# A change to a kernel

A Trainium2 kernel in raw Bass. Each change is traced through the code before it is run; then its result is given, and at the end why.

## The inputs

From the reference program:

~~~python
kernel_name = 'mk_adaln_d1_jaxref_r8_37ece9'
~~~

The reference program's inputs, by name, type and shape:

~~~text
L0_attn_x: float32 [8, 256, 128]
L0_attn_wq: float32 [128, 8, 128]
L0_attn_wk: float32 [128, 8, 128]
L0_attn_wv: float32 [128, 8, 128]
L0_attn_wo: float32 [8, 128, 128]
L0_ffn_Wqkv: float32 [6, 128, 3072]
L0_ffn_q_scale: float32 [6, 64]
L0_ffn_k_scale: float32 [6, 64]
L0_ffn_Wo: float32 [6, 1024, 128]
L0_ffn_ln_g: float32 [6, 128]
L0_ffn_ln_b: float32 [6, 128]
L0_ffn_W1: float32 [6, 128, 682]
L0_ffn_b1: float32 [6, 682]
L0_ffn_W2: float32 [6, 341, 128]
L0_ffn_b2: float32 [6, 128]
L0_c: float32 [8, 128]
L0_wmod: float32 [128, 768]
~~~

## The kernel

This version passes the check below. Parts that the changes do not touch are left out, as marked.

~~~python
from contextlib import ExitStack
import numpy as np
import concourse.bass as bass
from concourse import mybir
F32 = mybir.dt.float32
BF16 = mybir.dt.bfloat16
F32R = mybir.dt.float32r
ACT = mybir.ActivationFunctionType
ALU = mybir.AluOpType
AX = mybir.AxisListType
P = 128
B, T, M = 8, 256, 128
NT = T // P
CH = 512
INNER = 1024
GROUPS = INNER // CH
DEPTH, HB, DB, WIN = 6, 16, 64, 32
NW = T // WIN
# ... lines 19 to 38 left out
TURNP_BANK = [[4, 3, 3, 1], [3, 6, 5, 1]]
# ... lines 40 to 45 left out
class Tally:
    def __init__(self, sem, per, credit=0, step=1):
        self.sem, self.per, self.credit, self.step = sem, per, credit, step
    def at(self, it, k=0):
        return it * (self.per * self.step) + (self.credit + (k + 1) * self.step)
def build(nc, x, wq, wk, wv, wo, Wqkv, q_scale, k_scale, Wo, ln_g, ln_b, W1, b1, W2, b2, c, wmod,
          eye_in, masks_in, ropeA_in, ropeB_in, out):
    with ExitStack() as ctx:
        def sb(name, shape, dt=F32):
            return ctx.enter_context(nc.sbuf_tensor(name, shape, dt))
        def ev(name, per, credit=0, step=1):
            e = Tally(ctx.enter_context(nc.semaphore(name)), per, credit, step)
            events.append(e)
            return e
        events = []
        eye = sb("eye", [P, 3, P])
        ident, down, wrap = (eye[:, n, :] for n in range(3))
# ... lines 63 to 65 left out
        x0 = part(0, 2048, "p (n m) -> p n m", m=M)
        woA = part(2048, 1024, "p (h m) -> p h m", m=M)
        ropeA = part(3072, 512, "p (t n d) -> p t n d", t=NT, n=2)
        wm = early[:, 3584:4352]
        ptA = part(4352, 768, "p (s n) -> p s n", s=2)
        ln1 = part(5120, 256, "p (t m) -> p t m", m=M)
        ln = part(5376, 256, "p (t m) -> p t m", m=M)
        ident16 = sb("ident16", [P, P], BF16)
        maskA = sb("maskA", [P, 3 * P], BF16)
        maskB = sb("maskB", [P, CH], BF16)
        ropeB = sb("ropeB", [P, NT, 4, DB])
        rope = sb("rope", [P, NT, 4, DB])
        qks = sb("qks", [P, 4, DB])
        wqkvA = sb("wqkvA", [P, 3, INNER])
        wqkvB = wqkvA
        w_high = sb("w_high", [P, 3, INNER], F32R)
        w_low = sb("w_low", [P, 3, INNER], F32R)
        woB = sb("woB", [P, PAIRS, M])
        w1 = sb("w1", [P, 2 * F])
        w2 = sb("w2", [P, 3, M])
        b1c = sb("b1c", [P, 2, len(FCH)])
        b2b = sb("b2b", [P, 1, M])
        lng = sb("lng", [P, 1])
        lnb = sb("lnb", [P, 1])
        x1 = sb("x1", [P, B * NT, M])
        xr = sb("xr", [P, B * NT, M])
        gb = sb("gb", [P, B, M])
        cr = sb("cr", [B, M])
        cT = sb("cT", [P, 4, B])
        s1T = sb("s1T", [P, B, 2])
        s1 = sb("s1", [P, 2])
        stat = sb("stat", [P, NT, 6])
        mv = sb("mv", [P, NT, 2])
        rstd = sb("rstd", [P, NT])
        st1 = sb("st1", [P, NT, 6])
        mv1 = sb("mv1", [P, NT, 2])
        rstd1 = sb("rstd1", [P, NT])
        n1 = sb("n1", [P, NT])
        n2 = sb("n2", [P, NT])
        nt = sb("nt", [P, 2, 64])
        neg_half = sb("neg_half", [P, FT])
        xcur = sb("xcur", [P, NT, M])
        xsh = sb("xsh", [P, 2, T], F32R)
        xsl = sb("xsl", [P, 2, T], F32R)
        sq = sb("sq", [P, 2, CH])
        ra = sb("ra", [P, QK, CH])
        rb = sb("rb", [P, 2, CH])
        mod = ra[:, 2, :].rearrange("p (n m) -> p n m", m=M)
        gate, ga = (ra[:, 3, n * 2 * M:(n + 1) * 2 * M].rearrange("p (n m) -> p n m", m=M) for n in range(2))
        yo = ra[:, 4, 0:T].rearrange("p (t m) -> p t m", m=M)
        hT = ra[:, 4, T:2 * T]
        cb = ra[:, 5, 0:P]
        qn = sb("qn", [P, 4, CH])
        ss = sb("ss", [P, QK, 8])
        sx = sb("sx", [P, 64])
        rs = sb("rs", [P, 2, 64])
        v = [sb(f"v{g}", [P, NT, CH]) for g in range(GROUPS)]
        vs = [sb(f"vs{g}", [P, NT, CH]) for g in range(GROUPS)]
        qd = [sb(f"qd{g}", [P, 4, NW, 2 * WIN]) for g in range(GROUPS)]
        kT = [sb(f"kT{g}", [P, 4, WIN + T]) for g in range(GROUPS)]
        qT = [a[:, :, :, :].rearrange("p h w q -> p (h w q)")[:, 0:4 * T].rearrange("p (h t) -> p h t", h=4)
              for a in qd]
        dif = sb("dif", [P, 2, CH])
        mask_f = dif
        pr = sb("pr", [P, 2, CH])
        mx = sb("mx", [P, 2, 8])
        sm = sb("sm", [P, 2, 8])
        rl = sb("rl", [P, 2, 8])
        pt = sb("pt", [P, 2, 4, 2, 2, 2 * WIN])
        oT = [sb("oT", [P, PAIRS, T]), part(0, 2048, "p (k t) -> p k t", t=T)]
        fst = sb("fst", [P, FT, 6])
        fmv = sb("fmv", [P, FT, 2])
        frs = sb("frs", [P, FT])
        fnt = sb("fnt", [P, FT])
        fx = sb("fx", [P, FT, M])
        fln = part(2048, 512, "p (t m) -> p t m", m=M)
        xnT = early[:, 2560:3072]
        gel = part(3072, 1024, "p (n k) -> p n k", n=2)
        gT = part(4096, 1536, "p (n k) -> p n k", n=3)
        def bank(name):
            return ctx.enter_context(nc.psum_tensor(name, [P, CH], F32))
        pQ = [bank("pQ0"), bank("pQ1")]
        pT = bank("pT")
        pS = [bank("pS0"), bank("pS1")]
        pP = bank("pP")
        pO = bank("pO")
# ... lines 152 to 158 stand in the diff
        a_cT = ev("a_cT", 1)
        a_e = ev("a_e", 1)
        a_si = ev("a_si", 3)
        a_mt = ev("a_mt", 1)
        a_m1 = ev("a_m1", 1)
        a_st = ev("a_st", 2)
        a_r1 = ev("a_r1", ROOT)
        a_ln = ev("a_ln", 1)
        a_hT = ev("a_hT", 1, 1)
        a_hc = ev("a_hc", 1, 1)
        a_pj = ev("a_pj", NCH, NCH)
        a_ev = ev("a_ev", GROUPS * NT, 2)
        a_ab = ev("a_ab", QK, 2)
        a_qn = ev("a_qn", QK, 2)
        a_tr = ev("a_tr", QK, 4)
        a_tc = ev("a_tc", QK, 1)
        a_S = ev("a_S", HA, HA)
        a_mx = ev("a_mx", HA)
        a_nm = ev("a_nm", HA)
        a_ex = ev("a_ex", HA, 2)
        a_rl = ev("a_rl", HA)
        a_pn = ev("a_pn", HA)
        a_pt = ev("a_pt", HA, 2)
        a_pc = ev("a_pc", HA, 1)
        a_pv = ev("a_pv", HA, HA)
        a_oc = ev("a_oc", HA, 2)
        a_wo = ev("a_wo", 1, 1)
        a_cb = ev("a_cb", 1)
        a_mo = ev("a_mo", 1, 1)
        a_mc = ev("a_mc", 1, 1)
        a_g = ev("a_g", 6)
        a_y = ev("a_y", 2, 2)
        a_s2 = ev("a_s2", 2)
        a_r2 = ev("a_r2", ROOT)
        a_l2 = ev("a_l2", 1)
        a_x = ev("a_x", 2, 2)
        e_wq = ev("e_wq", 1, step=16 * 3)
        e_qk = ev("e_qk", 1, step=16 * 6)
        e_wo = ev("e_wo", 1, step=16)
        e_ln = ev("e_ln", 1, step=16 * 3)
        e_w1 = ev("e_w1", 1, step=16)
        e_b1 = ev("e_b1", 1, step=16 * 6)
        e_w2 = ev("e_w2", 1, step=16 * 3)
        b_z = ev("b_z", 1)
        b_rp = ev("b_rp", 1, 1)
        b_wh = ev("b_wh", 3 * GROUPS)
        b_wl = ev("b_wl", GROUPS)
        def past(name, per):
            return ev(name, per, per * 2 * (LAG + 1))
        b_xc = past("b_xc", 1)
        b_xt = past("b_xt", 1)
        b_xh = past("b_xh", 1)
        b_xs = past("b_xs", 1)
        b_pj = past("b_pj", NCH)
        b_ev = past("b_ev", GROUPS * NT)
        b_sq = past("b_sq", QK)
        b_ss = past("b_ss", QK)
        b_rs = past("b_rs", NORM)
        b_ab = past("b_ab", QK)
        b_ad = past("b_ad", QK)
        b_qn = past("b_qn", QK)
        b_tr = past("b_tr", QK)
        b_tc = past("b_tc", QK)
        b_vs = [ev(f"b_vs{g}", 1, step=16 * 2) for g in range(GROUPS)]
        b_S = past("b_S", UNITS)
        b_mx = past("b_mx", UNITS)
        b_sub = past("b_sub", UNITS)
        b_ex = past("b_ex", UNITS)
        b_sm = past("b_sm", UNITS)
        b_rl = past("b_rl", UNITS)
        b_pn = past("b_pn", UNITS)
        b_pt = past("b_pt", UNITS)
        b_pc = past("b_pc", UNITS)
        b_pv = past("b_pv", PAIRS)
        b_oc = past("b_oc", UNITS)
        b_wo = past("b_wo", 1)
        b_wx = past("b_wx", 1)
        f_sh = past("f_sh", 1)
        f_xa = past("f_xa", 1)
        f_xs = past("f_xs", 1)
# ... lines 239 to 251 left out
        o_out = ev("o_out", FP, step=16)
        block = ctx.enter_context(nc.Block())
        def barrier(e, n):
            e.drain().then_inc(e_bar.sem, 1)
            e.wait_ge(e_bar.sem, (n + 1) * 4)
            e.sem_inc(e_hold.sem, 1)
        def inverse_root(e, root, it, y, var, tmp):
            e.sem_inc(e_hold.sem, 1)
# ... lines 260 to 262 left out
        def moments(e, seen, it, stats, mv_, tiles_):
            e.sem_inc(e_hold.sem, 1)
            for t, x_ in enumerate(tiles_):
# ... lines 266 to 268 left out
            e.sem_inc(e_hold.sem, 1)
# ... lines 270 to 284 left out
        def norm1_stats(e, it, b):
            moments(e, a_st, it, st1, mv1, tiles2(x0, b))
# ... lines 287 to 289 left out
        def norm1(e, it, b):
            e.wait_ge(a_r1.sem, a_r1.at(it, ROOT - 1))
            e.wait_ge(a_hT.sem, a_hT.at(it, -1))
            for t, x_ in enumerate(tiles2(x0, b)):
                i = e.tensor_scalar(ln1[:, t, :], x_, mv1[:, t, 0:1], rstd1[:, t:t + 1], ALU.subtract, ALU.mult)
            i.then_inc(a_ln.sem, 1)
        def norm1_turn(e, it, first=False):
# ... lines 297 to 299 left out
            for t in range(NT):
                i = e.transpose(pM[:, t * P:(t + 1) * P], ln1[:, t, :], ident)
            i.then_inc(a_hT.sem, 1)
        def pick1(e, it, b):
            e.wait_ge(a_hc.sem, a_hc.at(it, -1))
            e.sem_inc(e_hold.sem, 1)
# ... lines 306 to 312 left out
        def proj_a(e, it, c_):
# ... lines 314 to 317 left out
            e.matmul(pQ[c_ % 2][:, :], hT[:, t * P:(t + 1) * P], wqkvA[:, kind, g * CH:(g + 1) * CH],
# ... lines 319 to 324 left out
        def rotate_a(e, it, j):
# ... lines 326 to 330 left out
            cos, sin = (ropeA[:, t:t + 1, n, :].rearrange("p o (s d) -> p o s d", s=2).to_broadcast(shape)
# ... lines 332 to 340 left out
        def turn_a(e, it, j):
# ... lines 342 to 345 left out
            for h in range(4):
                i = e.transpose(pT[:, h * P:(h + 1) * P], qn[:, j % 4, h * P:(h + 1) * P], ident)
            i.then_inc(a_tr.sem, 1)
        def turn_copy_a(e, it, j):
# ... lines 350 to 353 left out
            dst = kT[g][:, :, WIN + t * P:WIN + (t + 1) * P] if isk else qT[g][:, :, t * P:(t + 1) * P]
            e.copy(dst, pT[:, :].rearrange("p (h q) -> p h q", h=4)).then_inc(a_tc.sem, 1)
        spans = ((0, P), (P, 3 * P))
        def scores_a(e, it, h):
# ... lines 358 to 360 left out
            e.matmul(pS[s][:, 0:3 * P], ident16[:, :], maskA[:, :], start=True, stop=False,
                     skip_group_check=True)
            for t, (lo, hi) in enumerate(spans):
# ... lines 364 to 367 left out
        def max_a(e, it, h):
# ... lines 369 to 371 left out
            for t, (lo, hi) in enumerate(spans):
# ... lines 373 to 376 left out
        def exponent_a(e, it, h):
# ... lines 378 to 380 left out
            for t, (lo, hi) in enumerate(spans):
# ... lines 382 to 384 left out
        def soft_norm_a(e, it, h):
# ... lines 386 to 389 left out
            for t, (lo, hi) in enumerate(spans):
                i = e.tensor_scalar(pr[:, s, lo:hi], pr[:, s, lo:hi], rl[:, s, t:t + 1], None, ALU.mult)
            i.then_inc(a_pn.sem, 1)
        def turn_p_a(e, it, h):
            e.wait_ge(a_pn.sem, a_pn.at(it, h))
            e.wait_ge(a_pc.sem, a_pc.at(it, h - 1))
            for n in range(3):
                i = e.transpose(pP[:, n * P:(n + 1) * P], pr[:, h % 2, n * P:(n + 1) * P], ident)
# ... lines 398 to 402 left out
        def values_a(e, it, h, shared=None):
# ... lines 404 to 419 left out
        def spread(e, it, b):
            e.wait_ge(a_mo.sem, a_mo.at(it, -1))
            e.sem_inc(e_hold.sem, 1)
            e.tensor_copy(cb[:, :], cT[:, 3, bass.ds(b, 1)].to_broadcast([P, P])).then_inc(a_cb.sem, 1)
        def modulation(e, it, turned):
            e.wait_ge(a_cb.sem, a_cb.at(it))
            e.wait_ge(a_tc.sem, a_tc.at(*turned))
            e.matmul(pT[:, :], cb[:, :], wm[:, 2 * M:6 * M], start=True, stop=True).then_inc(a_mo.sem, 1)
# ... lines 428 to 445 left out
        def out_a(e, it):
            e.wait_ge(a_oc.sem, a_oc.at(it, HA - 1))
            for t in range(NT):
                for h in range(HA):
                    i = e.matmul(pO[:, t * M:(t + 1) * M], oT[0][:, h, t * P:(t + 1) * P], woA[:, h, :],
                                 start=(h == 0), stop=(h == HA - 1))
            i.then_inc(a_wo.sem, 1)
        def residual_a(e, it, b):
# ... lines 454 to 458 left out
            e.tensor_tensor(x1[:, bass.ds(b * NT, NT), :], x0[:, bass.ds(b * NT, NT), :], yo[:, :, :], ALU.add)\
# ... lines 460 to 465 left out
        def norm2(e, it, b):
            e.wait_ge(a_r2.sem, a_r2.at(it, ROOT - 1))
            e.wait_ge(a_x.sem, a_x.at(it, -2))
            for t, x_ in enumerate(tiles2(x1, b)):
                i = e.tensor_scalar(ln[:, t, :], x_, mv[:, t, 0:1], rstd[:, t:t + 1], ALU.subtract, ALU.mult)
            i.then_inc(a_l2.sem, 1)
        def modulate2(e, it, b):
# ... lines 473 to 478 left out
            e.sem_inc(e_hold.sem, 1)
            e.tensor_tensor(xr[:, bass.ds(b * NT, NT), :], ln[:, :, :], mod[:, 1:2, :].to_broadcast([P, NT, M]),
                            ALU.add).then_inc(a_x.sem, 1)
        def slot_a_pe(e, it, g, F, K, L, nxt=False):
# ... lines 483 to 534 left out
            if L:
                copy_p_a(e, il, hl)
            if K:
                turn_copy_a(e, ib, jb + 1)
            if L:
                copy_o_a(e, il, hl)
            if K:
                turn_copy_a(e, ib, jb + 2)
            if F:
                move_v_a(e, it, c0 + 2)
            if K:
                turn_copy_a(e, ib, jb + 3)
                exponent_a(e, ib, h0)
            if L and g == 1:
                modulation_copy(e, il)
            if K:
                exponent_a(e, ib, h0 + 1)
                copy_p_a(e, ib, h0)
                exponent_a(e, ib, h0 + 2)
                copy_p_a(e, ib, h0 + 1)
                copy_o_a(e, ib, h0)
                exponent_a(e, ib, h0 + 3)
                copy_p_a(e, ib, h0 + 2)
                copy_o_a(e, ib, h0 + 1)
            if F:
                move_v_a(e, it, c0 + 5)
            if K:
                copy_o_a(e, ib, h0 + 2)
        def slot_a_dve(e, it, b, g, F, K, L, nxt=False):
            ib, gb_ = (it, g - 1) if g else (it - 1, GROUPS - 1)
            il, j0, h0 = it - 1, 4 * g, 4 * gb_
            ahead, behind = F and nxt and g == 0, L and g == 1
            if F:
                rotate_a(e, it, j0)
            if ahead:
                norm1_stats(e, it + 1, b + 1)
            if F:
                rotate_a(e, it, j0 + 1)
            if K:
                max_a(e, ib, h0)
            if F:
                rotate_a(e, it, j0 + 2)
            if K:
                max_a(e, ib, h0 + 1)
                soft_norm_a(e, ib, h0)
            if behind:
                gates(e, il, b - 1)
                residual_a(e, il, b - 1)
            if K:
                soft_norm_a(e, ib, h0 + 1)
                max_a(e, ib, h0 + 2)
            if F:
                rotate_a(e, it, j0 + 3)
            if K:
                max_a(e, ib, h0 + 3)
                soft_norm_a(e, ib, h0 + 2)
            if ahead:
                norm1(e, it + 1, b + 1)
            if behind:
                norm2(e, il, b - 1)
            if K:
                soft_norm_a(e, ib, h0 + 3)
            if F and g == 1 and nxt:
                modulate1(e, it + 1)
        def slot_a_pool(e, it, b, g, F, L, nxt=False):
            il, j0 = it - 1, 4 * g
            if L and g == 1:
                spread(e, il, b - 1)
            if F:
                add_a(e, it, j0)
                add_a(e, it, j0 + 1)
            if F and g == 0 and nxt:
                norm1_root(e, it + 1)
            if F and g == 1 and nxt:
                pick1(e, it + 1, b + 1)
            if L and g == 1:
                norm2_root(e, il)
                modulate2(e, il, b - 1)
            if F:
                add_a(e, it, j0 + 2)
# ... lines 615 to 622 stand in the diff
            slot_a_pe(e, B - 1, 0, True, True, True)
            slot_a_pe(e, B - 1, 1, True, True, True)
            slot_a_pe(e, B, 0, False, True, True)
            slot_a_pe(e, B, 1, False, False, True)
        def part_a_act(e):
            slot_a_act(e, 0, 0, True, False, False)
            slot_a_act(e, 0, 1, True, True, False)
            with e.Fori(1, B - 1) as b:
                slot_a_act(e, b, 0, True, True, True)
                slot_a_act(e, b, 1, True, True, True)
            slot_a_act(e, B - 1, 0, True, True, True)
            slot_a_act(e, B - 1, 1, True, True, True)
            slot_a_act(e, B, 0, False, True, True)
            split_high(e, 0, 0)
# ... lines 637 to 647 stand in the diff
            slot_a_dve(e, B - 1, B - 1, 0, True, True, True)
            slot_a_dve(e, B - 1, B - 1, 1, True, True, True)
            slot_a_dve(e, B, B, 0, False, True, True)
            slot_a_dve(e, B, B, 1, False, False, True)
        def part_a_pool(e):
            pick1(e, 0, 0)
            norm1_root(e, 0)
            slot_a_pool(e, 0, 0, 0, True, False, True)
            slot_a_pool(e, 0, 0, 1, True, False, True)
            with e.Fori(1, B - 1) as b:
                slot_a_pool(e, b, b, 0, True, True, True)
                slot_a_pool(e, b, b, 1, True, True, True)
            slot_a_pool(e, B - 1, B - 1, 0, True, True)
            slot_a_pool(e, B - 1, B - 1, 1, True, True)
            slot_a_pool(e, B, B, 0, False, True)
            split_low(e, 0, 0)
            split_low(e, 0, 1)
            slot_a_pool(e, B, B, 1, False, True)
        lift = lambda y: y[:, :, :, :].rearrange("p n h d -> p (n h d)")
        def xt_copy(e, l, c):
            it, b = l * B + c, c % B
            e.wait_ge(b_xt.sem, b_xt.at(it, -1))
            e.sem_inc(e_hold.sem, 1)
            e.wait_ge(f_x.sem, f_x.at(l * FP + c // 2 - FP))
            e.sem_inc(e_hold.sem, 1)
            e.tensor_copy(xcur[:, :, :], xr[:, b * NT:(b + 1) * NT, :]).then_inc(b_xc.sem, 1)
        def xt_turn(e, l, c):
            it, o = l * B + c, banks[XT_BANK[c % 2]]
            e.wait_ge(b_xc.sem, b_xc.at(it))
            lo, hi = slice(0, HALF), slice(HALF, M)
            for t in range(NT):
                e.matmul(o[lo, t * P:(t + 1) * P], xcur[:, t, lo], ident, start=True, stop=True)
            e.matmul(o[hi, 0:P], xcur[:, 0, hi], down, start=True, stop=True)
            e.matmul(o[hi, P:T], xcur[:, 1, hi], down, start=True, stop=False, skip_group_check=True)
            e.matmul(o[hi, P:T], xcur[:, 0, hi], wrap, start=False, stop=True, skip_group_check=True)\
             .then_inc(b_xt.sem, 1)
        def xt_high(e, l, c):
            it = l * B + c
            e.wait_ge(b_xt.sem, b_xt.at(it))
            e.wait_ge(b_pj.sem, b_pj.at(it - 2, NCH - 1))
            e.copy(xsh[:, c % 2, :], banks[XT_BANK[c % 2]][:, 0:T]).then_inc(b_xh.sem, 1)
        def xt_low(e, l, c):
            it = l * B + c
            e.wait_ge(b_xh.sem, b_xh.at(it))
            e.tensor_tensor(xsl[:, c % 2, :], banks[XT_BANK[c % 2]][:, 0:T], xsh[:, c % 2, :].bitcast(F32),
                            ALU.subtract).then_inc(b_xs.sem, 1)
        def split_high(e, l, g):
            if isinstance(l, int) and l == DEPTH:
                return
            e.wait_ge(e_wq.sem, e_wq.at(l))
            e.sem_inc(e_hold.sem, 1)
            e.wait_ge(b_pj.sem, b_pj.at(l * B - 1, 6 * g + 5))
            e.sem_inc(e_hold.sem, 1)
            for n in range(3):
                e.copy(w_high[:, n, g * CH:(g + 1) * CH], wqkvB[:, n, g * CH:(g + 1) * CH]).then_inc(b_wh.sem, 1)
        def split_low(e, l, g):
            if isinstance(l, int) and l == DEPTH:
                return
            for n in range(3):
                c_ = slice(g * CH, (g + 1) * CH)
                e.wait_ge(b_wh.sem, b_wh.at(l, g * 3 + n))
                i = e.tensor_tensor(w_low[:, n, c_], wqkvB[:, n, c_], w_high[:, n, c_].bitcast(F32), ALU.subtract)
            i.then_inc(b_wl.sem, 1)
        def scaled_rope(e, l):
            if isinstance(l, int) and l == DEPTH:
                return
            e.wait_ge(e_qk.sem, e_qk.at(l))
            e.sem_inc(e_hold.sem, 1)
            e.wait_ge(b_ab.sem, b_ab.at(l * B - 1, QK - 1))
            e.sem_inc(e_hold.sem, 1)
            e.tensor_tensor(rope[:, :, :, :], ropeB[:, :, :, :],
                            qks[:, :, :].unsqueeze(1).to_broadcast([P, NT, 4, DB]), ALU.mult).then_inc(b_rp.sem, 1)
            e.wait_ge(b_rp.sem, b_rp.at(l))
            e.sem_inc(e_hold.sem, 1)
        def proj(e, l, c, n):
            it = l * B + c
            g, t, kind = chunk(n)
            if n == 0:
                e.wait_ge(b_xs.sem, b_xs.at(it))
            if c == 0 and n % 6 == 0:
                e.wait_ge(b_wl.sem, b_wl.at(l, g))
            o = banks[PROJ_BANK[c % 2][n]]
            for k, (x_, w) in enumerate(((xsh, w_high), (xsh, w_low), (xsl, w_high))):
# ... lines 731 to 799 left out
        def turn(e, l, c, j):
            e.wait_ge(b_qn.sem, b_qn.at(l * B + c, j))
            o = banks[TURN_BANK[c % 2][j]]
            for p in range(4):
                i = e.transpose(o[:, p * P:(p + 1) * P], qn[:, j % 4, p * P:(p + 1) * P], ident)
# ... lines 805 to 820 left out
        def scores(e, l, c, u):
# ... lines 822 to 825 left out
            e.matmul(o, ident16[:, :], maskB[:, :], start=True, stop=False, skip_group_check=True)
# ... lines 827 to 860 left out
        def turn_p(e, l, c, u):
            e.wait_ge(b_pn.sem, b_pn.at(l * B + c, u))
            o = banks[TURNP_BANK[c % 2][u]]
            for n in range(4):
                i = e.transpose(o[:, n * P:(n + 1) * P], pr[:, u % 2, n * P:(n + 1) * P], ident)
            i.then_inc(b_pt.sem, 1)
        def copy_p(e, l, c, u):
# ... lines 868 to 870 left out
            dst = pt[:, u % 2, :, :, :, :].rearrange("p n a b k -> p (n a) b k")
            src = groups(banks[TURNP_BANK[c % 2][u]])
            for h in range(2):
                i = e.copy(dst[64 * h:64 * h + 64, :, h, :], src[64 * h:64 * h + 64, :, :])
# ... lines 875 to 916 left out
        def move_values(e, l, c, g):
            it = l * B + c
            e.wait_ge(b_ev.sem, b_ev.at(it, 2 * g + 1))
            e.sem_inc(e_hold.sem, 1)
            e.wait_ge(b_pv.sem, b_pv.at(it - 1, 4 * g + 3))
            e.sem_inc(e_hold.sem, 1)
# ... lines 923 to 934 left out
        def l_first(e, l, q):
            it = l * FP + q
            e.wait_ge(b_wx.sem, b_wx.at(l * B + 2 * q + 1))
            e.sem_inc(e_hold.sem, 1)
            e.wait_ge(f_ln.sem, f_ln.at(it - 1))
            e.sem_inc(e_hold.sem, 1)
# ... lines 941 to 947 left out
        def l_stats(e, l, q):
            it = l * FP + q
            e.wait_ge(f_xa.sem, f_xa.at(it))
            e.sem_inc(e_hold.sem, 1)
            e.wait_ge(f_xs.sem, f_xs.at(it))
            e.sem_inc(e_hold.sem, 1)
# ... lines 954 to 956 left out
        def l_moments(e, l, q):
            it = l * FP + q
            e.wait_ge(f_st.sem, f_st.at(it, 0))
            e.sem_inc(e_hold.sem, 1)
# ... lines 961 to 975 left out
        def l_bias(e, l, q):
            it = l * FP + q
            e.wait_ge(f_sh.sem, f_sh.at(it))
            e.sem_inc(e_hold.sem, 1)
            e.wait_ge(f_xa.sem, f_xa.at(it))
            e.sem_inc(e_hold.sem, 1)
            if first(q):
                e.wait_ge(e_ln.sem, e_ln.at(l + q // FP))
                e.sem_inc(e_hold.sem, 1)
            xd = xr[:, tiles(q), :]
            e.tensor_tensor(xd, xd, b2b[:, :, :].to_broadcast([P, FT, M]), ALU.add).then_inc(f_xb.sem, 1)
        def l_turn(e, l, q):
            e.wait_ge(f_ln.sem, f_ln.at(l * FP + q))
            o = banks[LTURN_BANK]
            for t in range(FT):
                i = e.transpose(o[:, t * P:(t + 1) * P], fln[:, t, :], ident)
            i.then_inc(f_lt.sem, 1)
        def l_scale(e, l, q):
            it = l * FP + q
            if first(q):
                e.wait_ge(e_ln.sem, e_ln.at(l + q // FP))
                e.sem_inc(e_hold.sem, 1)
# ... lines 998 to 1013 left out
        def gelu(e, l, q, n):
            it, k = l * FP + q, FCH[n]
            if n == 0 and first(q):
                e.wait_ge(e_b1.sem, e_b1.at(l + q // FP))
                e.sem_inc(e_hold.sem, 1)
# ... lines 1019 to 1528 left out
                m_add(e, l, p - 2)
            if on(p - 1):
                l_moments(e, l, p - 1)
                l_norm(e, l, p - 1)
            if on(p):
                row_max(e, l, c + 1, 0)
        def pair_pool(e, l, p, on):
            c = 2 * p
            if on(p - 1):
                normalise(e, l, c - 1, 5)
            if on(p):
                xt_copy(e, l, c)
            if on(p - 1):
                rotate_add(e, l, c - 1, 7)
            if on(p - 1) and last(p - 1):
                split_low(e, l + (p - 1) // FP + 1, 1)
            if on(p):
                xt_copy(e, l, c + 1)
            if on(p - 1):
                normalise(e, l, c - 1, 6)
                soft_norm(e, l, c - 1, 0)
                normalise(e, l, c - 1, 7)
            if on(p):
                rotate_add(e, l, c, 0)
            if on(p - 1):
                soft_norm(e, l, c - 1, 1)
            if on(p):
                rotate_add(e, l, c, 1)
                rotate_add(e, l, c, 2)
                rotate_add(e, l, c, 3)
                rotate_add(e, l, c, 4)
            if on(p - 1):
                soft_norm(e, l, c - 1, 2)
            if on(p - 2):
                l_bias(e, l, p - 2)
            if on(p - 1):
                soft_norm(e, l, c - 1, 3)
            if on(p):
                rotate_add(e, l, c, 5)
                rotate_add(e, l, c, 6)
                normalise(e, l, c, 0)
                normalise(e, l, c, 1)
                normalise(e, l, c, 2)
                normalise(e, l, c, 3)
                rotate_add(e, l, c, 7)
                rotate_add(e, l, c + 1, 0)
                normalise(e, l, c, 4)
                normalise(e, l, c, 5)
                normalise(e, l, c, 6)
                rotate_add(e, l, c + 1, 1)
                rotate_add(e, l, c + 1, 2)
                normalise(e, l, c, 7)
            if on(p) and last(p):
                split_low(e, l + 1, 0)
            if on(p):
                rotate_add(e, l, c + 1, 3)
                soft_norm(e, l, c, 0)
                soft_norm(e, l, c, 1)
                rotate_add(e, l, c + 1, 4)
                rotate_add(e, l, c + 1, 5)
                rotate_add(e, l, c + 1, 6)
                soft_norm(e, l, c, 2)
            if on(p - 1):
                l_first(e, l, p - 1)
            if on(p):
                soft_norm(e, l, c, 3)
                normalise(e, l, c + 1, 0)
                normalise(e, l, c + 1, 1)
                normalise(e, l, c + 1, 2)
                normalise(e, l, c + 1, 3)
                normalise(e, l, c + 1, 4)
            if on(p - 1):
                l_root(e, l, p - 1)
        def stream(e, pair):
            for p in range(FP):
                pair(e, 0, p, lambda q: q >= 0)
            with e.Fori(1, DEPTH) as l:
                for p in range(FP):
                    pair(e, l, p, lambda q: True)
        def remainder(e, pair):
# ... lines 1609 to 1615 stand in the diff
                i = e.matmul(pO[:, n * B:(n + 1) * B], wm[:, n * M:(n + 1) * M], cT[:, 3, :], start=True, stop=True)
            i.then_inc(a_mt.sem, 1)
            barrier(e, 0)
            part_a_pe(e)
            barrier(e, 1)
# ... lines 1621 to 1627 stand in the diff
            barrier(e, 0)
            part_a_act(e)
            barrier(e, 1)
            e.wait_ge(b_z.sem, b_z.at(0))
            e.sem_inc(e_hold.sem, 1)
            stream(e, pair_act)
            remainder(e, pair_act)
        def finish(e, q):
            e.wait_ge(f_x.sem, f_x.at((DEPTH - 1) * FP + q))
            y = xr[:, tiles(q), :].rearrange("p (b t) m -> p b t m", t=NT)
            e.tensor_tensor(y, y, gb[:, 2 * q:2 * q + 2, :].unsqueeze(2).to_broadcast([P, 2, NT, M]), ALU.mult)\
             .then_inc(o_m.sem, 1)
            e.wait_ge(o_m.sem, o_m.at(q, 0))
            e.tensor_tensor(x1[:, tiles(q), :], x1[:, tiles(q), :], xr[:, tiles(q), :], ALU.add).then_inc(o_m.sem, 1)
        def dve_program(e):
            e.memset(neg_half[:, :], -0.5)
            e.memset(pt[:, :, :, :, :, :], 0.0)
# ... lines 1645 to 1655 stand in the diff
            e.reciprocal(cT[:, 2, :], cT[:, 1, :]).then_inc(a_si.sem, 1)
            e.wait_ge(a_si.sem, a_si.at(0, 1))
            e.tensor_tensor(cT[:, 3, :], cT[:, 0, :], cT[:, 2, :], ALU.mult).then_inc(a_si.sem, 1)
            e.wait_ge(a_mt.sem, a_mt.at(0))
            e.tensor_scalar(s1T[:, :, 0], pO[:, B:2 * B], 1.0, None, ALU.add)
            e.tensor_copy(s1T[:, :, 1], pO[:, 0:B])
            barrier(e, 0)
            part_a_dve(e)
            barrier(e, 1)
            for g in range(GROUPS):
                i = e.memset(qd[g][:, :, :, :], 0.0)
            i.then_inc(b_z.sem, 1)
            scaled_rope(e, 0)
            stream(e, pair_dve)
            remainder(e, pair_dve)
# ... lines 1671 to 1677 stand in the diff
            stream(e, pair_pool)
            remainder(e, pair_pool)
        def load_projection(e, l):
            for n in range(3):
                w = Wqkv[bass.ds(l, 1), :, n * INNER:(n + 1) * INNER].rearrange("o m c -> (o m) c")
                e.dma_start(wqkvB[:, n, :], w).then_inc(e_wq.sem, 16)
        def load_scales(e, l):
            row = lambda a, n: a[bass.ds(l, 1), n].to_broadcast([P, n.stop - n.start])
            lo, hi, full = slice(0, DB // 2), slice(DB // 2, DB), slice(0, DB)
            for n, a in enumerate((q_scale, k_scale)):
                e.dma_start(qks[:, 2 * n, full], row(a, full)).then_inc(e_qk.sem, 16)
                e.dma_start(qks[:, 2 * n + 1, lo], row(a, hi)).then_inc(e_qk.sem, 16)
                e.dma_start(qks[:, 2 * n + 1, hi], row(a, lo)).then_inc(e_qk.sem, 16)
        def load_out(e, l):
            e.wait_ge(b_wo.sem, b_wo.at(l * B - 1))
            e.sem_inc(e_hold.sem, 1)
            e.dma_start(woB[:, :, :], Wo[bass.ds(l, 1), :, :].rearrange("o (k p) m -> p (o k) m", p=P))\
             .then_inc(e_wo.sem, 16)
        def load_norm(e, l):
            e.wait_ge(f_xb.sem, f_xb.at(l * FP - 1))
            e.sem_inc(e_hold.sem, 1)
            e.wait_ge(f_xn.sem, f_xn.at(l * FP - 1))
            e.sem_inc(e_hold.sem, 1)
            e.dma_start(b2b[:, 0, :], b2[bass.ds(l, 1), :].to_broadcast([P, M])).then_inc(e_ln.sem, 16)
            e.dma_start(lng[:, :], ln_g[bass.ds(l, 1), :].rearrange("o m -> m o")).then_inc(e_ln.sem, 16)
            e.dma_start(lnb[:, :], ln_b[bass.ds(l, 1), :].rearrange("o m -> m o")).then_inc(e_ln.sem, 16)
        def load_hidden(e, l):
            e.wait_ge(f_hg.sem, f_hg.at(l * FP - 1, 2))
            e.sem_inc(e_hold.sem, 1)
            e.wait_ge(f_ha.sem, f_ha.at(l * FP - 1, 2))
            e.sem_inc(e_hold.sem, 1)
            e.dma_start(w1[:, :], W1[bass.ds(l, 1), :, :].rearrange("o m f -> (o m) f")).then_inc(e_w1.sem, 16)
            e.wait_ge(f_G.sem, f_G.at(l * FP - 1, 2))
            e.sem_inc(e_hold.sem, 1)
            for n, k in enumerate(FCH):
                for h in range(2):
                    lo = h * F + n * P
                    e.dma_start(b1c[0:k, h, n:n + 1], b1[bass.ds(l, 1), lo:lo + k].rearrange("o f -> f o"))\
                     .then_inc(e_b1.sem, 16)
        def load_second(e, l):
            e.wait_ge(f_y.sem, f_y.at(l * FP - 1, 2))
            e.sem_inc(e_hold.sem, 1)
            for n, k in enumerate(FCH):
                e.dma_start(w2[0:k, n, :], W2[bass.ds(l, 1), n * P:n * P + k, :].rearrange("o f m -> (o f) m"))\
                 .then_inc(e_w2.sem, 16)
        def load_ahead(e, l):
            e.wait_ge(b_wl.sem, b_wl.at(l - 1, GROUPS - 1))
            e.sem_inc(e_hold.sem, 1)
            load_projection(e, l)
            e.wait_ge(b_rp.sem, b_rp.at(l - 1))
            e.sem_inc(e_hold.sem, 1)
            load_scales(e, l)
        @block.sync
        def _(e):
# ... lines 1732 to 1744 stand in the diff
            with e.Fori(0, DEPTH - 1) as l:
                load_ahead(e, l + 1)
                move_values(e, l, 0, 0)
                move_values(e, l, 0, 1)
                load_out(e, l)
                move_values(e, l, 1, 0)
                move_values(e, l, 1, 1)
                load_norm(e, l)
                move_values(e, l, 2, 0)
                move_values(e, l, 2, 1)
                load_hidden(e, l)
                move_values(e, l, 3, 0)
                load_second(e, l)
                move_values(e, l, 3, 1)
                move_values(e, l, 4, 0)
                move_values(e, l, 4, 1)
                move_values(e, l, 5, 0)
                move_values(e, l, 5, 1)
                move_values(e, l, 6, 0)
                move_values(e, l, 6, 1)
                move_values(e, l, 7, 0)
                move_values(e, l, 7, 1)
            l = DEPTH - 1
            e.sem_inc(e_wq.sem, e_wq.step)
            e.sem_inc(e_qk.sem, e_qk.step)
            move_values(e, l, 0, 0)
            move_values(e, l, 0, 1)
            load_out(e, l)
            move_values(e, l, 1, 0)
            move_values(e, l, 1, 1)
            load_norm(e, l)
            move_values(e, l, 2, 0)
            move_values(e, l, 2, 1)
            load_hidden(e, l)
            move_values(e, l, 3, 0)
            load_second(e, l)
            move_values(e, l, 3, 1)
            move_values(e, l, 4, 0)
            move_values(e, l, 4, 1)
            move_values(e, l, 5, 0)
            move_values(e, l, 5, 1)
            move_values(e, l, 6, 0)
            move_values(e, l, 6, 1)
            move_values(e, l, 7, 0)
            move_values(e, l, 7, 1)
            for q in range(FP):
                e.wait_ge(o_m.sem, o_m.at(q, 1))
                e.dma_start(out[2 * q:2 * q + 2, :, :].rearrange("b (t p) m -> p (b t) m", p=P), x1[:, tiles(q), :])\
                 .then_inc(o_out.sem, 16)
            e.wait_ge(o_out.sem, o_out.at(0, FP - 1))
        @block.gpsimd
        def _(e):
            pool_program(e)
        @block.vector
        def _(e):
            dve_program(e)
        @block.scalar
        def _(e):
            act_program(e)
        @block.tensor
        def _(e):
            pe_program(e)
def tables():
    f = np.float32
    pos = np.arange(T, dtype=f)
    half = DA // 2
    freq = np.power(f(10000.0), (-np.arange(half) / f(half)).astype(f)).astype(f)
    rad = (pos[:, None] * freq[None, :]).astype(f)
    c, s = np.cos(rad).astype(f), np.sin(rad).astype(f)
    ropeA = np.stack([np.concatenate([c, c], -1), np.concatenate([-s, s], -1)], 1)
    hb = np.arange(0, DB, 2, dtype=f)
    inv = (f(1.0) / np.power(f(10000.0), hb / f(DB))).astype(f)
    rad = (pos[:, None] * inv[None, :]).astype(f)
    c, s = np.cos(rad).astype(f), np.sin(rad).astype(f)
    base = ((hb + f(0.4 * DB)) / f(1.4 * DB)).astype(f)
    power = ((pos - T // 2) / f(WIN // 2)).astype(f)
    sc = np.power(base[None, :], power[:, None]).astype(f)
    iv = (f(1.0) / sc).astype(f)
    cat = lambda a, b: np.concatenate([a, b], -1)
    ropeB = np.stack([cat(c * sc, c * sc), cat(-s * sc, s * sc), cat(c * iv, c * iv), cat(-s * iv, s * iv)], 1)
# ... lines 1825 to 1827 left out
    maskA = np.concatenate([diag, np.zeros((P, P), f), diag, np.zeros((P, P), f)], 1)
    maskB = np.zeros((2, 2, WIN, 2, NW // 2, 2 * WIN), f)
    r, kk = np.arange(WIN)[:, None], np.arange(2 * WIN)[None, :]
    band = np.where((kk < r) | (kk > r + WIN), f(NEG), f(0))
    maskB += band[None, None, :, None, None, :]
    maskB[0, :, :, :, 0, :WIN] = NEG
    masks = np.ascontiguousarray(np.stack([maskA, maskB.reshape(P, CH)], 1).astype(f))
    eye = np.stack([np.eye(P, dtype=f), np.eye(P, k=1, dtype=f), np.eye(P, k=1 - P, dtype=f)], 1)
    return np.ascontiguousarray(eye), masks, lay(ropeA), lay(ropeB)
# ... lines 1837 to 1839 left out
def kernel(**inputs):
# ... lines 1841 to 1844 left out
    for name, table in zip(("eye", "masks", "rope_a", "rope_b"), tables()):
# ... lines 1846 to 1853 left out
~~~

## The check

Each version is built for the chip and then run in the instruction-level simulator with its race detector on. The run must end, and the outputs must be finite and agree with the reference within bounds. A version can fail by a data race, a semaphore race, a deadlock, NaN or inf, wrong values, a read of memory that it has not written, or a refusal by the build. The simulator fills memory that was never written with NaN and refuses most reads of bytes that still belong to an earlier tile.

## Change 1, to the kernel above

~~~diff
--- before.py
+++ after.py
@@ -152,7 +152,12 @@
         pM = bank("pM")
         pV = [pO, pM]
         banks = [x_[:, :] for x_ in (pQ[0], pQ[1], pP, pT, pS[0], pS[1], pO, pM)]
-        e_const = ev("e_const", 1, step=16 * 11)
+        e_mod = ev("e_mod", 1, step=16 * 3)
+        e_x = ev("e_x", 2, step=16)
+        e_w = ev("e_w", 3, step=16)
+        e_rope = ev("e_rope", 1, step=16)
+        e_mask = ev("e_mask", 1, step=16)
+        e_out = ev("e_out", 2, step=16)
         e_set = ev("e_set", 1)
         e_hold = ev("e_hold", 1)
         e_bar = ev("e_bar", 1)
@@ -615,8 +620,11 @@
                 add_a(e, it, j0 + 3)
         def part_a_pe(e):
             norm1_turn(e, 0, first=True)
+            e.wait_ge(e_w.sem, e_w.at(0, 2))
             slot_a_pe(e, 0, 0, True, False, False)
+            e.wait_ge(e_set.sem, e_set.at(0))
             slot_a_pe(e, 0, 1, True, True, False, True)
+            e.wait_ge(e_out.sem, e_out.at(0, 1))
             with e.Fori(1, B - 1) as b:
                 slot_a_pe(e, b, 0, True, True, True, True)
                 slot_a_pe(e, b, 1, True, True, True, True)
@@ -637,11 +645,22 @@
             split_high(e, 0, 1)
             slot_a_act(e, B, 1, False, False, True)
         def part_a_dve(e):
+            e.wait_ge(e_x.sem, e_x.at(0, 0))
+            e.sem_inc(e_hold.sem, 1)
             norm1_stats(e, 0, 0)
             norm1(e, 0, 0)
             modulate1(e, 0)
+            e.wait_ge(e_rope.sem, e_rope.at(0))
             slot_a_dve(e, 0, 0, 0, True, False, False, True)
+            e.wait_ge(e_mask.sem, e_mask.at(0))
+            e.tensor_copy(ident16[:, :], ident)
+            e.tensor_copy(maskA[:, :], mask_f[:, 0, 0:3 * P])
+            e.tensor_copy(maskB[:, :], mask_f[:, 1, :]).then_inc(e_set.sem, 1)
             slot_a_dve(e, 0, 0, 1, True, True, False, True)
+            e.wait_ge(e_x.sem, e_x.at(0, 1))
+            e.sem_inc(e_hold.sem, 1)
+            e.wait_ge(e_out.sem, e_out.at(0, 1))
+            e.sem_inc(e_hold.sem, 1)
             with e.Fori(1, B - 1) as b:
                 slot_a_dve(e, b, b, 0, True, True, True, True)
                 slot_a_dve(e, b, b, 1, True, True, True, True)
@@ -1609,7 +1628,7 @@
             for p in range(LAG):
                 pair(e, DEPTH, p, lambda q: q < 0)
         def pe_program(e):
-            e.wait_ge(e_set.sem, e_set.at(0))
+            e.wait_ge(e_mod.sem, e_mod.at(0))
             e.transpose(pM[:, 0:B], cr[:, :], eye[0:B, 0, 0:B]).then_inc(a_cT.sem, 1)
             e.wait_ge(a_si.sem, a_si.at(0, 2))
             for n in range(2):
@@ -1621,7 +1640,6 @@
             stream(e, pair_pe)
             remainder(e, pair_pe)
         def act_program(e):
-            e.wait_ge(e_set.sem, e_set.at(0))
             e.wait_ge(a_cT.sem, a_cT.at(0))
             e.activation(cT[:, 1, :], pM[:, 0:B], ACT.Exp, scale=-1.0)
             e.copy(cT[:, 0, :], pM[:, 0:B]).then_inc(a_e.sem, 1)
@@ -1645,11 +1663,6 @@
             for g in range(GROUPS):
                 e.memset(kT[g][:, :, 0:WIN], 0.0)
                 e.memset(vs[g][0:WIN, 0, :], 0.0)
-            e.wait_ge(e_const.sem, e_const.at(0))
-            e.tensor_copy(ident16[:, :], ident)
-            e.tensor_copy(maskA[:, :], mask_f[:, 0, 0:3 * P])
-            e.tensor_copy(maskB[:, :], mask_f[:, 1, :]).then_inc(e_set.sem, 1)
-            e.wait_ge(e_set.sem, e_set.at(0))
             e.wait_ge(a_e.sem, a_e.at(0))
             e.tensor_scalar(cT[:, 1, :], cT[:, 1, :], 1.0, None, ALU.add).then_inc(a_si.sem, 1)
             e.wait_ge(a_si.sem, a_si.at(0, 0))
@@ -1671,7 +1684,6 @@
             for q in range(FP):
                 finish(e, q)
         def pool_program(e):
-            e.wait_ge(e_set.sem, e_set.at(0))
             barrier(e, 0)
             part_a_pool(e)
             barrier(e, 1)
@@ -1732,13 +1744,19 @@
             for x_ in events:
                 if x_.credit:
                     e.sem_inc(x_.sem, x_.credit)
-            e.dma_start(x0[:, :, :], x.rearrange("b (t p) m -> p (b t) m", p=P)).then_inc(e_const.sem, 16)
-            for n, w in enumerate((wq, wk, wv)):
-                e.dma_start(wqkvA[:, n, :], w.rearrange("m h d -> m (h d)")).then_inc(e_const.sem, 16)
-            e.dma_start(woA[:, :, :], wo.rearrange("h d m -> d h m")).then_inc(e_const.sem, 16)
-            for dst, src in ((ropeA[:, :, :, :], ropeA_in), (ropeB[:, :, :, :], ropeB_in), (eye[:, :, :], eye_in),
-                             (mask_f[:, :, :], masks_in), (cr[:, :], c), (wm[:, :], wmod)):
-                e.dma_start(dst, src).then_inc(e_const.sem, 16)
+            for dst, src in ((cr[:, :], c), (eye[:, :, :], eye_in), (wm[:, :], wmod)):
+                e.dma_start(dst, src).then_inc(e_mod.sem, 16)
+            xs = x.rearrange("b (t p) m -> p (b t) m", p=P)
+            e.dma_start(x0[:, 0:2 * NT, :], xs[:, 0:2 * NT, :]).then_inc(e_x.sem, 16)
+            flat_w = lambda w: w.rearrange("m h d -> m (h d)")
+            e.dma_start(wqkvA[:, 0, :], flat_w(wq)).then_inc(e_w.sem, 16)
+            e.dma_start(ropeA[:, :, :, :], ropeA_in).then_inc(e_rope.sem, 16)
+            e.dma_start(wqkvA[:, 1, :], flat_w(wk)).then_inc(e_w.sem, 16)
+            e.dma_start(wqkvA[:, 2, :], flat_w(wv)).then_inc(e_w.sem, 16)
+            e.dma_start(mask_f[:, :, :], masks_in).then_inc(e_mask.sem, 16)
+            e.dma_start(x0[:, 2 * NT:, :], xs[:, 2 * NT:, :]).then_inc(e_x.sem, 16)
+            e.dma_start(woA[:, :, :], wo.rearrange("h d m -> d h m")).then_inc(e_out.sem, 16)
+            e.dma_start(ropeB[:, :, :, :], ropeB_in).then_inc(e_out.sem, 16)
             load_scales(e, 0)
             e.wait_ge(a_pj.sem, a_pj.at(B - 1, NCH - 1))
             load_projection(e, 0)
~~~

### Trace

1. The diff, hunk by hunk.
   - Semaphores: `e_const` (176) goes. `e_mod` (48), `e_x` (two of 16), `e_w` (three of 16), `e_rope` (16), `e_mask` (16) and `e_out` (two of 16) come.
   - `part_a_pe`: waits on `e_w` 48, `e_set` 1 and `e_out` 32.
   - `part_a_dve`: waits on `e_x` 16, `e_rope` 16, `e_mask` 16, `e_x` 32 and `e_out` 32; the copies into `ident16`, `maskA`, `maskB` move behind slot (0,0).
   - `pe_program`: first wait becomes `e_mod` 48.
   - `act_program` and `pool_program`: their `e_set` waits go.
   - `dve_program`: the `e_const` block goes.
   - sync: eleven loads become twelve, reordered; `x0` is split into tiles 0..3 and 4..15.

2. Values of `at`. The method returns `it * per * step + credit + (k + 1) * step`. `e_mod.at(0)` = 48 with three loads of 16. `e_w.at(0, 2)` = 48 with three loads. `e_out.at(0, 1)` = 32 with two. `e_rope.at(0)` and `e_mask.at(0)` are 16 with one load each. All of these are the whole total that the semaphore ever receives, so every contributing load must have finished. `e_x.at(0, 1)` = 32 is also the total. `e_x.at(0, 0)` = 16 is half of it, and is taken up in step 8.

3. Start of the kernel. PE waits `e_mod` 48 and then reads `cr` and `eye[0:B, 0, 0:B]`, both covered. Its `wm` matmuls into pO read the third load of the same group. ACT then waits `a_cT` and reads pM. DVE waits `a_e` before touching cT. No reader here needs `x0`, the weights or the masks. Pool goes straight to `barrier(e, 0)`, which needs four arrivals, each after a drain. PE arrives only after `e_mod`, and DVE only after its memsets and the s1T writes. So Pool's `pick1`, and the uses of `neg_half` and cT after the barrier, remain ordered. Closed by `e.wait_ge(e_bar.sem, (n + 1) * 4)`.

4. Masks. `mask_f = dif` is loaded by DMA and read only in the three copies, now after DVE's slot (0,0). Could something overwrite `dif` in between? Slot (0,0) has F true and K, L false, so DVE runs `rotate_a`, `norm1_stats` and `norm1`. The rotation body is left out; its visible neighbours use `ra`, `qn` and ropeA. ACT and PE could run ahead into slot (0,1), where K starts scores, but PE stands at `e.wait_ge(e_set.sem, e_set.at(0))`, and ACT's exponents need those scores. `ident` is read by DVE after barrier 0, which PE passed after `e_mod`. `maskB` is first used in the later stage, after barrier 1. No visible fault.

5. Could the `e_set` wait deadlock? DVE raises it after slot (0,0), which needs PE's projections of slot (0,0), issued before the wait. In that slot `norm1(1, 1)` waits `a_hT.at(1, -1)` = 1 + 1 + 0 = 2: one credit and one increment from `norm1_turn(e, 0, first=True)`. That is already issued too. The loads have no engine wait ahead of them on sync, so `e_w`, `e_mask` and `e_out` always fill. No cycle is visible.

6. Weights and tables. All three wqkvA slices are covered by `e_w` 48 before the first `proj_a`. ropeA is read by `rotate_a` on DVE after `e_rope`. woA is first read by `out_a`, for the earlier iteration with L true, hence inside the loop from b = 1, after PE's `e_out` 32. ropeB is read by `scaled_rope` on DVE, which waited `e_out` 32 too. `load_projection(e, 0)` still follows `a_pj` of the last batch.

7. `x0` extents. `x0[:, 0:2 * NT, :]` is tiles 0..3, batches 0 and 1. The first `norm1_stats(e, 0, 0)` reads tiles 0 and 1; in slot (0,0) `norm1_stats(e, it + 1, b + 1)` reads tiles 2 and 3. The loop's b = 1 reads batch 2, tiles 4 and 5, after `e_x` 32. At b = 6 it reads batch 7, tiles 14 and 15. Extents are right, provided the first wait really means that the first load has landed.

8. Does it? The wait is `e.wait_ge(e_x.sem, e_x.at(0, 0))`, that is `e_x` >= 16. The increments are 16 from the load of tiles 0..3 and 16 from `e.dma_start(x0[:, 2 * NT:, :], ...).then_inc(e_x.sem, 16)`. Between the two, sync issues the `wq`, ropeA, `wk`, `wv` and mask loads, with no wait anywhere; nothing on sync waits for the first x load. Both can be in flight together.

9. The Trainium skill's DMA page states that each participating engine posts its own +1, that completion is not FIFO per issuing engine, and that two DMAs in flight on one semaphore can let a wait pass before the earlier one has fully landed; it asks for one semaphore per in-flight slot. With 15 increments from load one and one from load two, 16 is met while a share of tiles 0..3 is missing. Distance in the queue makes this unlikely in time but orders nothing.

10. Is there another order that pins it? For the second increment to be ordered after DVE's wait, sync would have to wait for something DVE does after that wait; the printed sync lines between the two loads contain only `dma_start`. Its next wait is on `a_pj`, after both. So different increments can meet this wait. The older code never relies on a partial total among concurrent loads: `e_const` waited on 176 of 176, and `e_o` type counts such as `o_out.at(0, FP - 1)` wait for all.

11. Correction of a name in step 10: the output semaphore is `o_out` only; its single wait is the total of FP stores. Layer loads such as `e_w1` reuse a semaphore, but `load_hidden` waits for the consumers `f_hg` and `f_ha` of the previous layer first. The `e_x` pair is therefore the one place with a shared, unordered threshold.

12. Remaining: DMA operands are plain slices within x0 and wqkvA of matching shape, issued from sync with no cast. The five extra semaphores are a small growth. No SBUF is added.

13. Weighing. Deadlock, unwritten reads and mask overwrites show no visible line of failure. The fault is the threshold of 16 on `e_x`, shared by two unordered loads; it holds structurally whatever the timing, and it is met at DVE's first instruction of part A. The forecast is a semaphore race. The remaining doubt is whether the detector treats loads of one queue as ordered.

Verdict before the run: it fails with a semaphore race (chance of passing: 17 in 100).

### Result

The version failed with a semaphore race.

~~~text
SemaphoreRace: DVE (I-2423) waits for semaphore $101 e_x >= 16, which can be met by SP (I-117) (incremented it to 16) and also by SP (I-123) (incremented it to 32): on hardware the wait may pass after either.
~~~

## Trying a fix

Steps 8 to 10 found it. DVE's `e_x` >= 16 can be met by I-117 or I-123, evidently the `x0` loads of tiles 0..3 and 4..15. `e_x` must count only the first; `e_out`, already awaited in full before the loop, can take the second without another semaphore.

~~~diff
--- before.py
+++ after.py
@@ -154,9 +154,9 @@
         banks = [x_[:, :] for x_ in (pQ[0], pQ[1], pP, pT, pS[0], pS[1], pO, pM)]
         e_mod = ev("e_mod", 1, step=16 * 3)
-        e_x = ev("e_x", 2, step=16)
+        e_x = ev("e_x", 1, step=16)
         e_w = ev("e_w", 3, step=16)
         e_rope = ev("e_rope", 1, step=16)
         e_mask = ev("e_mask", 1, step=16)
-        e_out = ev("e_out", 2, step=16)
+        e_out = ev("e_out", 3, step=16)
         e_set = ev("e_set", 1)
         e_hold = ev("e_hold", 1)
@@ -625,5 +625,5 @@
             e.wait_ge(e_set.sem, e_set.at(0))
             slot_a_pe(e, 0, 1, True, True, False, True)
-            e.wait_ge(e_out.sem, e_out.at(0, 1))
+            e.wait_ge(e_out.sem, e_out.at(0, 2))
             with e.Fori(1, B - 1) as b:
                 slot_a_pe(e, b, 0, True, True, True, True)
@@ -658,7 +658,5 @@
             e.tensor_copy(maskB[:, :], mask_f[:, 1, :]).then_inc(e_set.sem, 1)
             slot_a_dve(e, 0, 0, 1, True, True, False, True)
-            e.wait_ge(e_x.sem, e_x.at(0, 1))
-            e.sem_inc(e_hold.sem, 1)
-            e.wait_ge(e_out.sem, e_out.at(0, 1))
+            e.wait_ge(e_out.sem, e_out.at(0, 2))
             e.sem_inc(e_hold.sem, 1)
             with e.Fori(1, B - 1) as b:
@@ -1755,5 +1753,5 @@
             e.dma_start(wqkvA[:, 2, :], flat_w(wv)).then_inc(e_w.sem, 16)
             e.dma_start(mask_f[:, :, :], masks_in).then_inc(e_mask.sem, 16)
-            e.dma_start(x0[:, 2 * NT:, :], xs[:, 2 * NT:, :]).then_inc(e_x.sem, 16)
+            e.dma_start(x0[:, 2 * NT:, :], xs[:, 2 * NT:, :]).then_inc(e_out.sem, 16)
             e.dma_start(woA[:, :, :], wo.rearrange("h d m -> d h m")).then_inc(e_out.sem, 16)
             e.dma_start(ropeB[:, :, :, :], ropeB_in).then_inc(e_out.sem, 16)
~~~

`e_x` now receives only 16, from tiles 0..3. `e_out` receives three times 16, and both its waits ask for the full 48, so neither wait has a choice of increments. DVE still waits for tiles 4..15 before the loop. PE now waits for that load too, but sync issues it without waiting on any engine, so no cycle arises. The remaining risk is a hidden race in left-out lines that the removed `e_set` waits used to order. Chance of passing: 85 in 100.

The patched version passed the check.

The patched version passed the same check, which confirms the cause; it was not run on a chip. The patch cures the fault: `e_x` counts one load, and both `e_out` waits ask for all three. PE now also waits for the load of tiles 4..15, which only DVE needs at that point. The printed lines show no other partial threshold shared by loads in flight. The hunks were tested only together.

## Why change 1 failed

The rule comes from the message and from the Trainium skill's DMA page: completions of one issuing engine are not FIFO, and a wait on a semaphore shared by two DMAs in flight can pass before the first has fully landed. Before the change, one `e_const` wait for the whole 16·11 = 176 protected these loads. A chip could be harmed too: the norm statistics could read tiles 0..3 partly unloaded. How often that would happen was not measured.

The trace in hindsight. Steps 8 and 9 decided it, and step 10 closed off any order from sync. Step 10's count "`o_out.at(0, FP - 1)`" is indeed a total.

Two steps have false words. Step 10 writes "`e_o` type counts" of a name that does not exist; the name is `o_out`, which step 11 corrects. Step 4 says that `mask_f` is read in the three copies; only the two into `maskA` and `maskB` read it, and the one into `ident16` reads `ident`.

Steps 4 and 6 rested partly on left-out bodies (`rotate_a`, the slot code of PE); the patched version's pass showed no fault there. The first result settles step 13's doubt: the detector does not treat these loads on one queue as ordered.

To carry over. When one load is split or one all-loads wait is broken up, check for each new wait that its threshold is the whole total of all DMAs that can be in flight on that semaphore; a load that a partial total does not count must go to another semaphore, join a group that is awaited in full, or be ordered after the wait or after the completion of the loads that the wait counts.
